# A change to a kernel

A Trainium2 kernel in raw Bass. Each change is traced through the code before it is run; then its result is given, and at the end why.

## The inputs

From the reference program:

~~~python
kernel_name = 'mk_gnn_ffn_d1_gnn_r8_116ae7'
~~~

The reference program's inputs, by name, type and shape:

~~~text
x: float32 [6250, 256]
src: int32 [100000]
dst: int32 [100000]
edge_attr_3: float32 [100000, 3]
L0_gnn_W: float32 [256, 256]
L0_gnn_a_src: float32 [8, 32]
L0_gnn_a_dst: float32 [8, 32]
L0_gnn_edge_W: float32 [256, 3]
L0_gnn_edge_b: float32 [256]
L0_gnn_bias: float32 [256]
L0_ffn_Wr: float32 [256, 8]
L0_ffn_br: float32 [8]
L0_ffn_ln_g: float32 [8, 256]
L0_ffn_ln_b: float32 [8, 256]
L0_ffn_W1: float32 [8, 256, 1024]
L0_ffn_b1: float32 [8, 1024]
L0_ffn_W2: float32 [8, 1024, 256]
L0_ffn_b2: float32 [8, 256]
~~~

## The kernel

This version passes the check below. Parts that the changes do not touch are left out, as marked.

~~~python
from contextlib import ExitStack
import concourse.bass as bass
from concourse import mybir
F32 = mybir.dt.float32
I32 = mybir.dt.int32
ALU = mybir.AluOpType
ACT = mybir.ActivationFunctionType
AX = mybir.AxisListType
ds = bass.ds
P = 128
N, IN, H, D, EF, E = 6250, 256, 8, 32, 3, 100000
X, HID, TOPK = 8, 1024, 2
HD = H * D
KH = IN // P
HW = H * (D + 1)
HS = HD + H
J = -(-N // P)
# ... lines 18 to 20 left out
U = 2
UE = U * P
CS = 8
CT = CS * U
SLOTS = -(-(-(-E // UE) + J - 1) // CS) * CS
PAIRS = SLOTS - J + 1
T = PAIRS * U
NCH = SLOTS // CS
EP = T * P
R = 8
SG = -(-SLOTS // P)
TS = SLOTS * U
HALVES = 2 * NCH
RING, RENC, HJ, OH, OT = 18, 5, 4, 4, 3
LAG = 2 * CS
# ... lines 36 to 43 left out
assert GROUPS * GT == J and SLOTS % CS == 0 and RING % 2 == 0
# ... lines 45 to 50 left out
ACC_WORDS = J * HS
# ... lines 52 to 65 left out
def merge_stats(nc, dve, st, mv, turn, merged, var_made):
# ... lines 67 to 70 left out
    nc.vector.tensor_tensor(mv[:, 1, :], mv[:, 1, :], mv[:, 1, :], ALU.mult).then_inc(merged, 1)
    nc.vector.tensor_scalar(mv[:, 4, :], mv[:, 0, :], 0.5, None, ALU.mult)
    dve.wait_ge(merged, turn * 4 + 4)
    nc.vector.scalar_tensor_tensor(mv[:, 3, :], mv[:, 1, :], IN / 4.0, mv[:, 2, :], ALU.mult, ALU.add).then_inc(var_made, 1)
def prepare(nc, c, d):
    with ExitStack() as ctx:
# ... lines 77 to 86 left out
        class Region:
            def __init__(self, start, end):
                self.at, self.end = start, end
            def take(self, n, rows=slice(0, P)):
# ... lines 91 to 93 left out
        work, lists = Region(H_AT + J * HS, ACC_AT), Region(ACC_AT, REST_AT)
        row = slice(0, 1)
# ... lines 96 to 99 left out
        rhs_h = work.take(KH * HS).rearrange("p (k n) -> p k n", k=KH)
        zeros = work.take(UE)
# ... lines 102 to 112 left out
        dst_rows, src_rows, rel, src_f, ea_rows = (lists.take(SG * n).rearrange("p (g e) -> p g e", g=SG) for n in (UE, UE, UE, UE, (EF + 1) * UE))
        link = lists.take(SG * UE)
# ... lines 115 to 118 left out
        pairs = dict(k=U)
        dst_pairs, src_pairs, ea_pairs = (table.rearrange("(s k) e -> s (k e)", **pairs) for table in (d.dst_rows, d.src_rows, d.ea_rows))
        ps = c.psum
# ... lines 122 to 125 left out
        bank = lambda k: 2 if k == GT - 1 else k % 2
        block = ctx.enter_context(nc.Block())
        @block.gpsimd
        def _(pool):
            ia = dict(allow_small_or_imprecise_dtypes=True)
            pool.iota(c.iota_row[:, :], [[1, P]], base=0, channel_multiplier=0, **ia).then_inc(consts_made, 1)
            pool.iota(c.iota_p[:, :], [[0, 1]], base=0, channel_multiplier=1, **ia).then_inc(consts_made, 1)
# ... lines 133 to 146 left out
        def _(sp):
            with nc.allow_non_contiguous_dma(reason="last target of each edge pair"):
                sp.dma_start(hi_row.bitcast(I32), dst_pairs.rearrange("s e -> e s")[UE - 1:UE, :]).then_inc(hi_loaded, 16)
# ... lines 150 to 162 left out
            def tables(n):
                i, k0, k1 = cuts[n]
                sp.wait_ge(h_copied, i * GT + k1 + 2)
                sp.dma_start(d.h_tab[(i * GT + k0) * P:(i * GT + k1) * P, :].rearrange("(k p) n -> p k n", p=P),
                             h_all[:, (i * GT + k0) * HS:(i * GT + k1) * HS].rearrange("p (k n) -> p k n", k=k1 - k0)).then_inc(rows_stored, 16)
            def attributes(g):
                of = ea_rows[:, g, :].rearrange("p (k f e) -> p k f e", k=U, f=EF + 1)
                to = d.ea_slots[:, g * P:(g + 1) * P, :].rearrange("f p (k e) -> p k f e", k=U)
                for k in range(U):
# ... lines 172 to 185 left out
            with nc.allow_non_contiguous_dma(reason="last target of the slot before"):
                sp.dma_start(prev, d.rel[0:SG * P, UE - 1:UE].rearrange("(g p) e -> p (g e)", p=P)).then_inc(prev_loaded, 16)
            tables(4)
            sp.wait_ge(links_made, 3)
            sp.dma_start(d.link.rearrange("(g p k) e -> p g (k e)", p=P, k=U), link.rearrange("p (g e) -> p g e", g=SG)).then_inc(c.links_stored, 16)
# ... lines 191 to 195 left out
        def _(act):
# ... lines 197 to 199 left out
            for k in range(KH):
                act.dma_start(rhs_h[:, k, 0:HD], d.WT[k * P:(k + 1) * P, :]).then_inc(w_loaded, 16)
            for r in range(4):
                heads = d.ew.rearrange("f (h d) -> f h d", d=D + 1)[:, r % 2 * 4:r % 2 * 4 + 4, 0:D]
                act.dma_start(c.ew[32 * r:32 * r + EF + 1, :].rearrange("f (h d) -> f h d", d=D), heads).then_inc(small_loaded, 16)
# ... lines 205 to 212 left out
            def take_xT(i, k):
                act.wait_ge(xT_made, i * GT + (k + 1))
                act.wait_ge(h_made, i * GT + (k + 1))
                nc.scalar.copy(xT[:, bank(k), :], ps[:, XT + bank(k), 0:IN]).then_inc(xT_copied, 1)
            def take_h(i, k):
                act.wait_ge(h_made, i * GT + (k + 3))
                nc.scalar.copy(h_all[:, ds((i * GT + k) * HS, HS)], ps[:, HB + bank(k), 0:HS]).then_inc(h_copied, 1)
            def turn_back(q):
                act.wait_ge(turned, q + 1)
                to = c.nrel[:, q * 4 * P:(q + 1) * 4 * P].rearrange("p (g s k) -> p g k s", s=P, k=U)
                of = ps[:, VAL + q, 0:4 * P].rearrange("p (g k s) -> p g k s", s=P, k=U)
# ... lines 224 to 240 left out
        def _(pe):
# ... lines 242 to 254 left out
            def turn(i, k):
                pe.wait_ge(xn_made, i * GT + (k + 1))
                pe.wait_ge(xT_copied, i * GT + (k + 1))
                for m in range(KH):
                    last = nc.tensor.transpose(ps[:, XT + bank(k), m * P:(m + 1) * P], xn[:, k, m * P:(m + 1) * P], c.ident[:, :])
                last.then_inc(xT_made, 1)
            def project(i, k):
                pe.wait_ge(xT_copied, i * GT + (k + 3))
                pe.wait_ge(h_copied, i * GT + (k + 1))
                for m in range(KH):
                    last = nc.tensor.matmul(ps[:, HB + bank(k), 0:HS], xT[:, bank(k), m * P:(m + 1) * P], rhs_h[:, m, :],
                                            start=(m == 0), stop=(m == KH - 1))
                last.then_inc(h_made, 1)
            def turn_list(n, rows, made):
                pe.wait_ge(made, 1)
                for q in range(2):
                    if n:
                        pe.wait_ge(turned_back, q + 1)
                    for m in range(4):
                        last = nc.tensor.transpose(ps[:, VAL + q, m * P:(m + 1) * P], rows[:, 2 * q + m // U, m % U * P:(m % U + 1) * P], c.ident[:, :])
# ... lines 275 to 289 left out
        def _(dve):
# ... lines 291 to 293 left out
            nc.vector.tensor_scalar(c.ident[:, :], c.iota_row[:, :], c.iota_p[:, :], None, ALU.is_equal).then_inc(c.consts_ready, 1)
            nc.vector.tensor_scalar(c.tri[:, :], c.iota_row[:, :], c.iota_p[:, :], None, ALU.is_gt).then_inc(c.consts_ready, 1)
            nc.vector.tensor_scalar(p_by32.bitcast(I32), p_int.bitcast(I32), 5, None, ALU.logical_shift_right).then_inc(derived, 1)
            nc.vector.tensor_scalar(p_by8.bitcast(I32), p_int.bitcast(I32), 3, None, ALU.logical_shift_right).then_inc(derived, 1)
            nc.vector.tensor_scalar(c.low_t[:, :], low_row[0:H, :], c.iota_p[0:H, :], None, ALU.is_equal)
# ... lines 299 to 302 left out
            nc.vector.scalar_tensor_tensor(p_low, p_by8_f, -float(H), c.iota_p[:, :], ALU.mult, ALU.add).then_inc(derived, 1)
            nc.vector.tensor_scalar(c.block_ones[:, :], bo_row, p_by32_f, None, ALU.is_equal)
            nc.vector.tensor_scalar(c.tile_mask[:, :], c.iota_row[:, 0:CT], p_by8_f, None, ALU.is_equal)
            dve.wait_ge(derived, 5)
            nc.vector.tensor_scalar(c.low[:, :], c.iota_row[:, 0:H], p_low, None, ALU.is_equal)
# ... lines 308 to 322 left out
            def normalise(i, k):
                if i:
                    dve.wait_ge(xT_made, (i - 1) * GT + (k + 1))
                nc.vector.tensor_scalar(xn[:, k, :], x_all[:, (i * GT + k) * IN:(i * GT + k + 1) * IN], mv[:, 4, k:k + 1],
                                        rs[:, k:k + 1], ALU.subtract, ALU.mult).then_inc(xn_made, 1)
            tiles = rel.rearrange("p g (k e) -> p (g k) e", k=U)
            links = link.rearrange("p (t e) -> p t e", e=P)
            def targets_and_sources():
                dve.wait_ge(tiles_gathered, 16 * 3 * SG)
                dve.wait_ge(j_made, 2)
                nc.vector.tensor_tensor(rel, dst_rows.bitcast(I32), j_col.unsqueeze(2).to_broadcast([P, SG, UE]), ALU.subtract).then_inc(rel_made, 1)
                nc.vector.tensor_copy(src_f, src_rows.bitcast(I32)).then_inc(src_made, 1)
            def same_node():
                dve.wait_ge(rel_made, 1)
                nc.vector.tensor_tensor(links[:, :, 1:P], tiles[:, :, 1:P], tiles[:, :, 0:P - 1], ALU.is_equal).then_inc(links_made, 1)
                nc.vector.memset(links[:, :, 0:1], -BIG).then_inc(links_made, 1)
                for q in range(1, 4):
                    nc.vector.tensor_tensor(ends[:, :, q], rel[:, :, (0, 0, P - 1, P)[q]], rel[:, :, (0, P - 1, P, UE - 1)[q]], ALU.is_equal).then_inc(ends_same, 1)
                dve.wait_ge(links_made, 2)
                nc.vector.tensor_scalar(links[:, :, 1:P], links[:, :, 1:P], -0.5, 2 * BIG, ALU.add, ALU.mult).then_inc(links_made, 1)
            def turn_back(q):
                dve.wait_ge(turned, 2 + q + 1)
                to = c.src[:, q * 4 * P:(q + 1) * 4 * P].rearrange("p (g s k) -> p g k s", s=P, k=U)
                of = ps[:, VAL + q, 0:4 * P].rearrange("p (g k s) -> p g k s", s=P, k=U)
# ... lines 347 to 356 left out
            nc.vector.tensor_copy(rhs_h[:, :, HD:HS], ps[:, WA, 0:KH * H].rearrange("p (k h) -> p k h", k=KH)).then_inc(wa_copied, 1)
# ... lines 358 to 375 left out
            nc.vector.tensor_scalar(j_col_i.bitcast(I32), j_col, float(HS), None, ALU.mult).then_inc(t_made, 1)
            nc.vector.tensor_scalar(j_col, j_col, float(P), None, ALU.mult).then_inc(j_made, 1)
# ... lines 378 to 393 left out
def load_words(nc, row, engine):
    _, values = nc.values_load_multi_w_load_instructions(
        row, engines=(engine,), min_val=0, max_val=(J - 1) * HS,
        skip_runtime_bounds_check_because="t(s) is capped at PAIRS - 1, and s - t(s) lies from 0 to J - 1 as targets lie below N")
    return values
def edges(nc, c, d):
    with ExitStack() as ctx:
        (hd_done, enc_done, red_done, agg_done, back_done, turned, chained, spread, factored, flipped) = semaphores(
            nc, ctx, "g_hd", "g_enc", "g_red", "g_agg", "g_back", "g_turned", "g_chained", "g_spread", "g_factored", "g_flipped")
        (hj_made, relu_done, square_made, oh_made, red_taken, leaky_made, factor_made, exp_made, ex_made, first_kept) = semaphores(
            nc, ctx, "g_hj", "g_relu", "g_square", "g_oh", "g_redtaken", "g_leaky", "g_factor", "g_exp", "g_ex", "g_first")
        (oht_made, prod_made, msg_made, acc_made, alpha_made, scanned, ends_made, chain_scanned, fall_made,
         joined, shifted, diag_made, scale_made, rescaled, cleared, ends_listed) = semaphores(
            nc, ctx, "g_oht", "g_prod", "g_msg", "g_acc", "g_alpha", "g_scanned", "g_ends", "g_cscanned", "g_fall",
            "g_joined", "g_shifted", "g_diag", "g_scale", "g_rescaled", "g_cleared", "g_endl")
        gathered = semaphores(nc, ctx, *[f"g_gat{k}" for k in range(GATS)])
        rel_loaded = semaphores(nc, ctx, *[f"g_rel{b}" for b in range(OT)])
        ea_loaded = semaphores(nc, ctx, "g_ea0", "g_ea1")
        link_loaded = semaphores(nc, ctx, "g_link0", "g_link1")
        h_all = c.h_all
        acc = c.acc
        at, end = H_AT + J * HS, ACC_AT
        def take(n, rows=slice(0, P)):
            nonlocal at
            at += n
            assert at <= end
            return c.arena[rows, at - n:at]
        renc = take(RENC * 2 * 512).rearrange("p (b x e) -> p b x e", b=RENC, x=2)
        oht = take(OT * 4 * UE).rearrange("p (b e) -> p b e", b=OT)
        ea = take(2 * 512).rearrange("p (b e) -> p b e", b=2)
        hj = take(HJ * HD).rearrange("p (b n) -> p b n", b=HJ)
        assert at >= XB_AT + XB * GT * IN
        rows = take(RING * U * HS).rearrange("p (r k n) -> p r k n", r=RING, k=U)
        at, end = REST_AT, ARENA
        oh = take(OH * UE).rearrange("p (b k n) -> p b k n", b=OH, k=U)
        red = take(512)
        alpha, leaky, fwd, top, ex = (take(P) for _ in range(5))
        link = take(2 * (P + 1)).rearrange("p (b e) -> p b e", b=2)
        by_tile, picks = take(2 * CT), take(2 * CT)
        scale = take(H)
        first = take(2)
        heads = slice(0, H)
        chain_link = take(2 * (2 * CT + 1), heads).rearrange("p (b e) -> p b e", b=2)
        c_fwd = take(2 * 2 * CT, heads).rearrange("p (b e) -> p b e", b=2)
        c_top = take(2 * CT, heads)
        fall, diag = take(1, heads), take(H, heads)
        ps = c.psum
        ENC, HDT, AGG, SM = 0, 4, 6, 7
        TAIL = SLOTS - LAG
        sums_bank = lambda a: HDT if a > TAIL and (a - TAIL) % 2 else AGG
        ends = top[:, 0:P:P - 1]
        block = ctx.enter_context(nc.Block())
        def parts(ch):
            cut = min(CS, RING - ch * CS % RING)
            return [(0, cut)] + ([(cut, CS)] if cut < CS else [])
        def ring(ch, u0, u1):
            r0 = (ch * CS + u0) % RING
            return rows[:, r0:r0 + u1 - u0, :, :].rearrange("p r k n -> p (r k) n")
        @block.gpsimd
        def _(pool):
            pool.wait_ge(c.rows_stored, 16 * (GROUPS + 1))
            for s in range(SLOTS):
                half = s // 4
                if s % 4 == 0 and half >= 2:
                    pool.wait_ge(gathered[(half - 2) % GATS], ((half - 2) // GATS + 1) * 4 * U * 16)
                if s >= RING:
                    pool.wait_ge(agg_done, s - RING + 1)
                for k in range(U):
                    pool.indirect_dma_start(rows[:, s % RING, k, :], None, d.h_tab[:, :],
                                            bass.IndirectOffsetOnAxis(ap=c.src[:, s * U + k:s * U + k + 1], axis=0)).then_inc(gathered[half % GATS], 16)
        @block.sync
        def _(sp):
            def targets(half):
                if half >= OT:
                    sp.wait_ge(hd_done, 4 * (half - OT + 1))
                    sp.wait_ge(first_kept, (half - OT) // 2 + 1)
                sp.dma_start(oht[:, half % OT, :].rearrange("p (s e) -> p s e", e=UE), d.rel[1 + half * 4:1 + half * 4 + 4, :].partition_broadcast(P)
                             ).then_inc(rel_loaded[half % OT], 16)
            def attributes(half):
                if half >= 2:
                    sp.wait_ge(enc_done, half - 1)
                for r in range(4):
                    y = half * 4 + r // 2 * 2
                    sp.dma_start(ea[32 * r:32 * r + EF + 1, half % 2, :].rearrange("p (s e) -> p s e", e=UE), d.ea_slots[:, y:y + 2, :]
                                 ).then_inc(ea_loaded[half % 2], 16)
            def links(ch):
                if ch >= 2:
                    sp.wait_ge(shifted, ch - 1)
                sp.dma_start(link[:, ch % 2, 0:P], d.link[ch * CT:(ch + 1) * CT, :].unsqueeze(1).to_broadcast([CT, H, P])).then_inc(link_loaded[ch % 2], 16)
                sp.dma_start(chain_link[:, ch % 2, 0:2 * CT], d.ends[ch * 2 * CT:(ch + 1) * 2 * CT].partition_broadcast(H)).then_inc(link_loaded[ch % 2], 16)
            sp.wait_ge(c.lists_stored, 16 * U * SG)
            attributes(0)
# ... lines 486 to 494 left out
            for half in range(2, HALVES):
                attributes(half)
                if half + 1 < HALVES:
                    targets(half + 1)
                if half % 2 and half // 2 + 1 < NCH:
                    links(half // 2 + 1)
            sp.wait_ge(hd_done, SLOTS)
            sp.wait_ge(alpha_made, 2 * NCH)
            for b in range(XB):
                sp.dma_start(c.x2[b], d.x[b * GT * P:(b + 1) * GT * P, :].rearrange("(k p) i -> p k i", p=P)).then_inc(c.x_loaded[b], 16)
            w1 = c.arena[:, W1_AT:W1_AT + W1_WORDS].rearrange("p (k e n) -> p k e n", k=KH, e=X)
            for e in range(X):
                sp.dma_start(w1[:, :, e, :], d.W1[e].rearrange("(k p) n -> p k n", p=P)).then_inc(c.w1_loaded, 16)
        @block.scalar
        def _(act):
            def node_rows(s, js):
                if s >= HJ:
                    act.wait_ge(hd_done, (s - HJ) // 2 * 2 + 2)
                nc.scalar.copy(hj[:, s % HJ, :], h_all[:, ds(js[s % CS], HD)]).then_inc(hj_made, 1)
            def relu(g):
                half, y = divmod(g, 2)
                act.wait_ge(enc_done, half + 1)
                if g >= RENC:
                    act.wait_ge(red_done, (g - RENC) // 4 + 1)
                nc.scalar.activation(renc[:, g % RENC, :, :], ps[:, ENC + 2 * y:ENC + 2 * y + 2, :], ACT.Relu).then_inc(relu_done, 1)
            def one_hot(a):
                if a >= OH:
                    act.wait_ge(agg_done, a - OH + 1)
                for k in range(U):
                    nc.scalar.activation(oh[:, a % OH, k, :], c.iota_row[:, :], ACT.Square, bias=c.nrel[:, a * U + k:a * U + k + 1]).then_inc(square_made, 1)
                act.wait_ge(square_made, U * (a + 1))
                nc.scalar.activation(oh[:, a % OH, :, :], oh[:, a % OH, :, :], ACT.Relu, bias=c.ones[:, 0:1], scale=-1.0).then_inc(oh_made, 1)
            def first_edge(ch):
                act.wait_ge(oht_made, 2 * ch + 1)
                nc.scalar.copy(first[:, ch % 2:ch % 2 + 1], oht[:, 2 * ch % OT, 0:1]).then_inc(first_kept, 1)
            def sums(ch):
                act.wait_ge(red_done, ch + 1)
                nc.scalar.copy(red, ps[:, SM, :]).then_inc(red_taken, 1)
            def by_head(ch):
                act.wait_ge(turned, ch + 1)
                nc.scalar.copy(leaky, ps[:, SM, 0:P]).then_inc(leaky_made, 1)
            def factor(ch):
                act.wait_ge(fall_made, ch + 1)
                nc.scalar.activation(fall, fall, ACT.Exp).then_inc(factor_made, 1)
            def exponent(ch):
                act.wait_ge(shifted, ch + 1)
                nc.scalar.activation(ex, ex, ACT.Exp).then_inc(exp_made, 1)
            def weights(ch):
                act.wait_ge(flipped, ch + 1)
                for n, (u0, u1) in enumerate(parts(ch)):
                    last = nc.scalar.copy(ring(ch, u0, u1)[:, :, HD:HS], ps[:, SM, P + u0 * U * H:P + u1 * U * H].rearrange("p (t h) -> p t h", h=H))
                last.then_inc(ex_made, 1)
            js = load_words(nc, c.slot_j[0:1, 0:CS], mybir.EngineType.Activation)
            node_rows(0, js)
            node_rows(1, js)
            for i in range(NCH + 2):
                for k in range(CS):
                    s, a, ch = CS * i + k, CS * i + k - LAG, i - 1
                    if 0 <= ch < NCH:
                        if k == 1:
                            sums(ch)
                        if k == 3:
                            by_head(ch)
                        if k == 5:
                            factor(ch)
                        if k == 6:
                            exponent(ch)
                        if k == 7:
                            weights(ch)
                    if i < NCH:
                        if k in (0, 2, 4, 6):
                            relu(4 * i + k // 2)
                        if k == 1:
                            first_edge(i)
                    if s + 2 < SLOTS:
                        if (s + 2) % CS == 0:
                            js = load_words(nc, c.slot_j[0:1, s + 2:s + 2 + CS], mybir.EngineType.Activation)
                        node_rows(s + 2, js)
                    if 0 <= a + 2 < SLOTS:
                        one_hot(a + 2)
        @block.tensor
        def _(pe):
            def encode(half):
                pe.wait_ge(ea_loaded[half % 2], (half // 2 + 1) * 4 * 16)
                pe.wait_ge(relu_done, 2 * half) if half else None
                for r in range(4):
                    rows_r = slice(32 * r, 32 * r + EF + 1)
                    last = nc.tensor.matmul(ps[:, ENC + r, :], c.ew[rows_r, :], ea[rows_r, half % 2, :], start=True, stop=True)
                last.then_inc(enc_done, 1)
            def expand(s):
                half, u = divmod(s // 2 * 2, 4)
                x = s % 2
                if u == 0 and x == 0:
                    pe.wait_ge(oht_made, half + 1)
                if x == 0:
                    pe.wait_ge(hj_made, s + 2)
                if s >= 2:
                    pe.wait_ge(prod_made, s - 1)
                for y in range(2):
                    last = nc.tensor.matmul(ps[:, HDT + x, y * UE:(y + 1) * UE], hj[:, (s // 2 * 2 + y) % HJ, x * P:(x + 1) * P],
                                            oht[:, half % OT, (u + y) * UE:(u + y + 1) * UE], start=True, stop=True)
                last.then_inc(hd_done, 1)
            def reduce(ch):
                pe.wait_ge(prod_made, CS * (ch + 1))
                if ch:
                    pe.wait_ge(ex_made, ch)
                for x in range(2):
                    for g in range(4):
                        last = nc.tensor.matmul(ps[32 * g:32 * g + 32, SM, :], c.block_ones[:, x * 32:(x + 1) * 32], renc[:, (4 * ch + g) % RENC, x, :],
                                                start=(x == 0), stop=(x == 1))
                last.then_inc(red_done, 1)
            def aggregate(a):
                pe.wait_ge(oh_made, a + 1)
                pe.wait_ge(msg_made, a + 1)
                if a:
                    pe.wait_ge(acc_made, a if a <= TAIL else a - 1)
                if a == TAIL + 1:
                    pe.wait_ge(prod_made, SLOTS)
                for k in range(U):
                    last = nc.tensor.matmul(ps[:, sums_bank(a), 0:HS], oh[:, a % OH, k, :], rows[:, a % RING, k, :], start=(k == 0), stop=(k == U - 1))
                last.then_inc(agg_done, 1)
            def to_edges(ch):
                pe.wait_ge(red_taken, ch + 1)
                for m in range(4):
                    last = nc.tensor.transpose(ps[:, SM, m * P:(m + 1) * P], red[:, m * P:(m + 1) * P], c.ident[:, :])
                last.then_inc(back_done, 1)
            def to_heads(ch):
                pe.wait_ge(alpha_made, 2 * ch + 2)
                nc.tensor.transpose(ps[:, SM, 0:P], alpha, c.ident[:, :]).then_inc(turned, 1)
            def chain(ch):
                pe.wait_ge(ends_made, ch + 1)
                nc.tensor.matmul(ps[0:H, SM, 0:2 * CT], c.low[:, :], by_tile, start=True, stop=True).then_inc(chained, 1)
            def join(ch):
                pe.wait_ge(chain_scanned, 2 * ch + 2)
                nc.tensor.matmul(ps[:, SM, 0:2 * CT], c.low_t[:, :], c_top, start=True, stop=True).then_inc(spread, 1)
            def factors(ch):
                pe.wait_ge(diag_made, ch + 1)
                nc.tensor.matmul(ps[:, SM, 0:H], c.ones[0:H, :], diag, start=True, stop=True).then_inc(factored, 1)
            def to_rows(ch):
                pe.wait_ge(exp_made, ch + 1)
                pe.wait_ge(scale_made, ch + 1)
                nc.tensor.transpose(ps[:, SM, P:2 * P], ex, c.ident[:, :]).then_inc(flipped, 1)
            encode(0)
            for i in range(NCH + 2):
                for k in range(CS):
                    s, a, ch = CS * i + k, CS * i + k - LAG, i - 1
                    now = 0 <= ch < NCH
                    if i < NCH:
                        expand(s)
                    if 0 <= a < SLOTS:
                        aggregate(a)
                    if now:
                        if k == 0:
                            reduce(ch)
                        if k == 1:
                            to_edges(ch)
                        if k == 2:
                            to_heads(ch)
                        if k == 3:
                            chain(ch)
                        if k == 4:
                            join(ch)
                        if k == 5:
                            factors(ch)
                        if k == 6:
                            to_rows(ch)
                    if i < NCH and k == 3:
                        encode(2 * i + 1)
                    if i + 1 < NCH and k == 7:
                        encode(2 * i + 2)
        @block.vector
# ... lines 666 to 672 stand in the diff
                dve.wait_ge(hd_done, s + 1)
                part = renc[:, g % RENC, x, :]
                nc.vector.scalar_tensor_tensor(part, part, c.a_dst[:, x:x + 1], ps[:, HDT + x, :], ALU.add, ALU.mult).then_inc(prod_made, 1)
            def message(a):
# ... lines 677 to 684 stand in the diff
                    dve.wait_ge(c.links_stored, 32)
                    dve.wait_ge(c.rel_stored, 16)
                    dve.wait_ge(ends_listed, 2)
                n = ACC_WORDS // CS
                nc.vector.memset(acc[:, k * n:(k + 1) * n], 0.0).then_inc(cleared, 1)
            def take_sums(a, js):
                if a == 0:
                    dve.wait_ge(cleared, 3 + CS)
                dve.wait_ge(agg_done, a + 1)
                if a:
                    dve.wait_ge(acc_made, a)
                if a % CS == 0 and a:
                    dve.wait_ge(rescaled, 2 * (a // CS))
                a_j = acc[:, ds(js[a % CS], HS)]
                nc.vector.tensor_tensor(a_j, a_j, ps[:, sums_bank(a), 0:HS], ALU.add).then_inc(acc_made, 1)
            def logits(ch):
                dve.wait_ge(back_done, ch + 1)
                for half in (2 * ch, 2 * ch + 1):
                    dve.wait_ge(gathered[half % GATS], (half // GATS + 1) * 4 * U * 16)
                sums = ps[:, SM, :].rearrange("p (m g r h) -> p g m r h", m=4, g=4, r=4)
                for u0, u1 in parts(ch):
                    g0, g1 = u0 // 2, u1 // 2
                    last = nc.vector.tensor_tensor(alpha[:, g0 * 4 * H:g1 * 4 * H].rearrange("p (g m h) -> p g m h", m=4, h=H), sums[:, g0:g1, :, 0, :],
                                                   ring(ch, u0, u1)[:, :, HD:HS].rearrange("p (g m) h -> p g m h", m=4), ALU.add)
                last.then_inc(alpha_made, 1)
                dve.wait_ge(alpha_made, 2 * ch + 1)
                nc.vector.scalar_tensor_tensor(alpha, alpha, 0.2, alpha, ALU.mult, ALU.max).then_inc(alpha_made, 1)
            def running_max(values, ch, n):
                b = ch % 2
                nc.vector.tensor_tensor_scan(fwd, link[:, b, 0:P], values, -BIG, ALU.min, ALU.max).then_inc(scanned, 1)
                dve.wait_ge(scanned, 4 * ch + n + 1)
                nc.vector.tensor_tensor_scan(top[:, ::-1], link[:, b, 1:P + 1][:, ::-1], fwd[:, ::-1], -BIG, ALU.min, ALU.max).then_inc(scanned, 1)
                dve.wait_ge(scanned, 4 * ch + n + 2)
            def tile_ends(ch):
                dve.wait_ge(leaky_made, ch + 1)
                dve.wait_ge(link_loaded[ch % 2], (ch // 2 + 1) * 32)
                running_max(leaky, ch, 0)
                nc.vector.tensor_tensor(by_tile.rearrange("p (t q) -> p t q", q=2), c.tile_mask[:, :].unsqueeze(2).to_broadcast([P, CT, 2]),
                                        ends.unsqueeze(1).to_broadcast([P, CT, 2]), ALU.mult).then_inc(ends_made, 1)
            def chain_tiles(ch):
                b = ch % 2
                before = c_fwd[:, 1 - b, 2 * CT - 1:2 * CT]
                dve.wait_ge(chained, ch + 1)
                nc.vector.tensor_tensor_scan(c_fwd[:, b, :], chain_link[:, b, 0:2 * CT], ps[0:H, SM, 0:2 * CT], before, ALU.min, ALU.max).then_inc(chain_scanned, 1)
# ... lines 729 to 735 left out
            def shift(ch):
                dve.wait_ge(spread, ch + 1)
                nc.vector.tensor_tensor(picks.rearrange("p (q t) -> p q t", q=2), ps[:, SM, 0:2 * CT].rearrange("p (t q) -> p q t", q=2),
                                        c.tile_mask[:, :].unsqueeze(1).to_broadcast([P, 2, CT]), ALU.mult).then_inc(joined, 1)
# ... lines 740 to 743 left out
                nc.vector.tensor_tensor(ex, leaky, top, ALU.subtract).then_inc(shifted, 1)
            def fall_factors(ch):
                dve.wait_ge(factor_made, ch + 1)
                eye = c.ident[0:H, 0:H]
                nc.vector.scalar_tensor_tensor(diag, eye, fall, eye, ALU.mult, ALU.subtract).then_inc(diag_made, 1)
            def node_scale(ch):
                dve.wait_ge(factored, ch + 1)
                dve.wait_ge(first_kept, ch + 1)
                nc.vector.tensor_scalar(scale, ps[:, SM, 0:H], first[:, ch % 2:ch % 2 + 1], 1.0, ALU.mult, ALU.add).then_inc(scale_made, 1)
            def rescale(ch, j):
                dve.wait_ge(scale_made, ch + 1)
                dve.wait_ge(acc_made, CS * ch)
                a_j = acc[:, ds(j, HD)].rearrange("p (h f) -> p h f", h=H)
                nc.vector.tensor_tensor(a_j, a_j, scale.unsqueeze(2).to_broadcast([P, H, D]), ALU.mult).then_inc(rescaled, 1)
                d_j = acc[:, ds(j + HD, H)]
                nc.vector.tensor_tensor(d_j, d_j, scale, ALU.mult).then_inc(rescaled, 1)
            nc.vector.memset(link[:, :, P:P + 1], -BIG).then_inc(cleared, 1)
            nc.vector.memset(chain_link[:, :, 2 * CT:2 * CT + 1], -BIG).then_inc(cleared, 1)
            nc.vector.memset(c_fwd, -BIG).then_inc(cleared, 1)
            select(0)
            select(1)
            dve.wait_ge(c.prev_loaded, 16)
            nc.vector.tensor_tensor(c.ends[:, :, 0], c.prev, c.rel[:, :, 0], ALU.is_equal).then_inc(ends_listed, 1)
            dve.wait_ge(ends_listed, 1)
            nc.vector.tensor_scalar(c.ends, c.ends, -0.5, 2 * BIG, ALU.add, ALU.mult).then_inc(ends_listed, 1)
            dve.wait_ge(cleared, 3)
            for i in range(NCH + 2):
                for k in range(CS):
                    s, a, ch = CS * i + k, CS * i + k - LAG, i - 1
                    now = 0 <= ch < NCH
                    if 0 <= a - 1 < SLOTS:
                        if k == 1:
                            js = load_words(nc, c.slot_j[0:1, a - 1:a - 1 + CS], mybir.EngineType.DVE)
                        take_sums(a - 1, js)
                    if now:
                        if k == 2:
                            logits(ch)
                        if k == 3:
                            tile_ends(ch)
                        if k == 4:
                            chain_tiles(ch)
                        if k == 5:
                            shift(ch)
                            fall_factors(ch)
                        if k == 6:
                            node_scale(ch)
                    if k == 0 and 1 <= ch - 1 < NCH:
                        j = load_words(nc, c.slot_j[0:1, CS * (ch - 1):CS * (ch - 1) + 1], mybir.EngineType.DVE)[0]
                        rescale(ch - 1, j)
                    if 0 < s <= SLOTS:
                        product(s - 1)
                    if 0 <= a + 1 < SLOTS:
                        message(a + 1)
                    if i == 1:
                        clear_sums(k)
                    if k == 1 and 1 <= i < NCH:
                        select(2 * i + 1)
                    if k == 7 and i + 1 < NCH:
                        select(2 * i + 2)
            take_sums(SLOTS - 1, js)
def attend(nc, c, d):
    with ExitStack() as ctx:
        (den_step, biased, mean_made, x2_made, stats, merged, var_made, sd_made, scale_made, xn_made, xT_made, xT_copied, logits_made, logits_copied) = semaphores(
            nc, ctx, "t_den", "t_biased", "t_mean", "t_x2", "t_stats", "t_merged", "t_var", "t_sd", "t_scale", "t_xn", "t_xT", "t_xTc", "t_lg", "t_lgc")
        x_loaded = c.x_loaded
        x2_stored, xn_stored = semaphores(nc, ctx, *[f"t_x2st{b}" for b in range(XB)]), semaphores(nc, ctx, "t_xnst0", "t_xnst1")
        acc = c.acc
        logits = c.arena[:, LOGITS_AT:LOGITS_AT + J * X]
        GW = GT * IN
        at, end = XB_AT + XB * GT * IN, XB_END
        def take(n):
            nonlocal at
            at += n
            assert at <= end
            return c.arena[:, at - n:at]
        x2 = c.x2
        xn = take(2 * GW).rearrange("p (b k i) -> p b k i", b=2, k=GT)
        xT = take(3 * IN).rearrange("p (b i) -> p b i", b=3)
        st = take(GT * 6).rearrange("p (k s) -> p k s", k=GT)
        mv = take(5 * GT).rearrange("p (s k) -> p s k", k=GT)
        sd, rs, shift = (take(2 * GT).rearrange("p (s k) -> p s k", s=2) for _ in range(3))
        den = take(J * H).rearrange("p (k h) -> p k h", k=J)
        eps2 = take(1)
        at, end = REST_AT, LOGITS_AT
        att = take(GW)
        l_scale = take(J)
        ps = c.psum
        LG = 3
        bank = lambda n: n % 3
        block = ctx.enter_context(nc.Block())
        def group(i):
            return slice(i * GT * P, (i + 1) * GT * P)
        @block.sync
        def _(sp):
            def load(i):
                sp.dma_start(x2[i % XB], d.x[group(i), :].rearrange("(k p) i -> p k i", p=P)).then_inc(x_loaded[i % XB], 16)
            for e in range(W2_LATE, X):
                sp.dma_start(c.w2[:, e], d.W2[e].rearrange("(h p) n -> p h n", p=P)).then_inc(c.w2_loaded, 16)
            for i in range(GROUPS):
                sp.wait_ge(x2_made, i + 1)
                sp.dma_start(d.out[group(i), :].rearrange("(k p) i -> p k i", p=P), x2[i % XB]).then_inc(x2_stored[i % XB], 16)
                if i and i - 1 + XB < GROUPS:
                    sp.wait_ge(x2_stored[(i - 1) % XB], 16 * ((i - 1) // XB + 1))
# ... lines 847 to 851 left out
        def _(act):
# ... lines 853 to 858 left out
            def take_xT(n):
# ... lines 860 to 862 left out
                nc.scalar.copy(xT[:, bank(n), :], ps[:, bank(n), 0:IN]).then_inc(xT_copied, 1)
# ... lines 864 to 879 left out
        def _(pe):
            def turn(n):
# ... lines 882 to 885 left out
                for m in range(KH):
                    last = nc.tensor.transpose(ps[:, bank(n), m * P:(m + 1) * P], xn[:, i % 2, k, m * P:(m + 1) * P], c.ident[:, :])
# ... lines 888 to 901 left out
        def _(dve):
            sums = acc.rearrange("p (k n) -> p k n", n=HS)
            def shares(n, k0, k1):
                nc.vector.tensor_scalar(den[:, k0:k1, :], sums[:, k0:k1, HD:HS], 1e-10, None, ALU.max).then_inc(den_step, 1)
                dve.wait_ge(den_step, 2 * n + 1)
                nc.vector.reciprocal(den[:, k0:k1, :], den[:, k0:k1, :]).then_inc(den_step, 1)
            def add_bias(i):
                dve.wait_ge(x_loaded[i % XB], 16 * (i // XB + 1))
                nc.vector.tensor_tensor(x2[i % XB], x2[i % XB], c.gnn_bias[:, :].unsqueeze(1).to_broadcast([P, GT, IN]), ALU.add).then_inc(biased, 1)
            def mean_of_rows(i):
# ... lines 912 to 914 left out
                nc.vector.tensor_tensor(att.rearrange("p (k h f) -> p k h f", k=GT, h=H), sums[:, i * GT:(i + 1) * GT, 0:HD].rearrange("p k (h f) -> p k h f", h=H),
                                        den[:, i * GT:(i + 1) * GT, :].unsqueeze(3).to_broadcast([P, GT, H, D]), ALU.mult).then_inc(mean_made, 1)
# ... lines 917 to 927 left out
            def scales(i):
# ... lines 929 to 933 left out
                nc.vector.tensor_tensor(shift[:, 0, :], mv[:, 4, :], rs[:, 1, :], ALU.mult).then_inc(scale_made, 1)
                nc.vector.tensor_tensor(l_scale[:, i * GT:(i + 1) * GT], sd[:, 1, :], rs[:, 0, :], ALU.mult).then_inc(scale_made, 1)
                dve.wait_ge(scale_made, 4 * i + 2)
                nc.vector.tensor_scalar(shift[:, 0, :], shift[:, 0, :], -1.0, None, ALU.mult).then_inc(scale_made, 1)
# ... lines 938 to 952 left out
            nc.vector.tensor_tensor(jx(logits), jx(ps[:, LG, 0:J * X]), l_scale.unsqueeze(2).to_broadcast([P, J, X]), ALU.mult).then_inc(logits_copied, 1)
            dve.wait_ge(logits_copied, 1)
            nc.vector.tensor_tensor(jx(logits), jx(logits), c.br[:, :].unsqueeze(1).to_broadcast([P, J, X]), ALU.add).then_inc(logits_copied, 1)
            dve.wait_ge(logits_copied, 2)
def route(nc, c, d):
    with ExitStack() as ctx:
# ... lines 959 to 968 left out
        same, score_, oh1, oh2, rest, total, before, tile_of = (take(C) for _ in range(8))
# ... lines 970 to 976 left out
        over_x = lambda ap: ap.unsqueeze(2).to_broadcast([P, J, X])
        over_j = lambda ap: ap.unsqueeze(1).to_broadcast([P, J, X])
# ... lines 979 to 990 left out
        ps = c.psum
# ... lines 992 to 1034 left out
        def _(dve):
            def choose(values, top, pick, onehot, n):
                nc.vector.tensor_reduce(top, jx(values), AX.X, ALU.max).then_inc(step, 1)
                dve.wait_ge(step, n + 1)
                nc.vector.tensor_tensor(jx(same), jx(values), over_x(top), ALU.is_equal).then_inc(step, 1)
                dve.wait_ge(step, n + 2)
                nc.vector.tensor_tensor(jx(score_), jx(same), over_j(rev), ALU.mult).then_inc(step, 1)
# ... lines 1042 to 1044 left out
                nc.vector.tensor_tensor(jx(onehot), over_j(rev), over_x(pick), ALU.is_equal).then_inc(step, 1)
# ... lines 1046 to 1048 left out
            nc.vector.scalar_tensor_tensor(rest, oh1, -3.0e38, logits, ALU.mult, ALU.add).then_inc(step, 1)
# ... lines 1050 to 1058 left out
            nc.vector.tensor_tensor(gate2, gap, gate1, ALU.mult).then_inc(step, 1)
            dve.wait_ge(ranks, 1)
            for e in range(X):
                nc.vector.tensor_tensor_scan(before[:, e:C:X], c.ones[:, 0:J], ps[:, 1, e:C:X], 0.0, ALU.mult, ALU.add).then_inc(step, 1)
# ... lines 1063 to 1067 left out
            nc.vector.tensor_tensor(m, count.unsqueeze(2).to_broadcast([P, X, J]), tile_start.unsqueeze(1).to_broadcast([P, X, J]),
# ... lines 1069 to 1072 left out
            nc.vector.tensor_tensor_scan(upto, c.ones[:, 0:X], tiles, 0.0, ALU.mult, ALU.add).then_inc(step, 1)
# ... lines 1074 to 1076 left out
            nc.vector.tensor_tensor(u, tile_id.unsqueeze(2).to_broadcast([P, XS_TILES, X]), upto.unsqueeze(1).to_broadcast([P, XS_TILES, X]),
                                    ALU.is_ge).then_inc(step, 1)
            dve.wait_ge(step, 31)
            nc.vector.tensor_scalar(offset, offset, float(P), None, ALU.mult).then_inc(step, 1)
# ... lines 1081 to 1086 left out
            nc.vector.tensor_tensor(oh1, oh1, before, ALU.mult).then_inc(step, 1)
            nc.vector.tensor_tensor(oh2, oh2, before, ALU.mult).then_inc(step, 1)
# ... lines 1089 to 1093 left out
            nc.vector.tensor_scalar(token_here, tile_start, c.iota_p[:, :], None, ALU.add).then_inc(list_step, 1)
            nc.vector.tensor_scalar(pad, c.iota_p[:, :], float(TOPK), float(TOPK * NP + 1), ALU.mult, ALU.add).then_inc(list_step, 1)
            dve.wait_ge(list_step, 3)
            nc.vector.tensor_scalar(tile_i.bitcast(I32), c.place_i[:, :], 7, None, ALU.logical_shift_right).then_inc(list_step, 1)
            for k in range(TOPK):
                nc.vector.tensor_scalar(value[:, k * J:(k + 1) * J], token_here, float(TOPK), float(k + 1), ALU.mult, ALU.add).then_inc(list_step, 1)
# ... lines 1100 to 1102 left out
            nc.vector.scalar_tensor_tensor(row_no, tile_no, -float(P), place, ALU.mult, ALU.add).then_inc(list_step, 1)
            dve.wait_ge(list_step, 8)
            dve.wait_ge(iotas, 4)
            for i in range(COLS // ROWS):
                cols = slice(i * ROWS, (i + 1) * ROWS)
                if i >= 2:
                    dve.wait_ge(picked, (i - 1) * ROWS)
                nc.vector.tensor_tensor(in_tile[:, i % 2], columns.unsqueeze(1).to_broadcast([P, ROWS, LIST_TILES]),
                                        tile_no[:, cols].unsqueeze(2).to_broadcast([P, ROWS, LIST_TILES]), ALU.is_equal).then_inc(tiles_made, 1)
                if i >= 2:
                    dve.wait_ge(listed, (i - 1) * ROWS)
                nc.vector.tensor_tensor(in_row[:, i % 2], c.iota_row[:, :].unsqueeze(1).to_broadcast([P, ROWS, P]),
                                        row_no[:, cols].unsqueeze(2).to_broadcast([P, ROWS, P]), ALU.is_equal).then_inc(rows_made, 1)
            dve.wait_ge(listed, COLS)
            nc.vector.tensor_scalar(unused, ps[:, 2, 0:LIST_TILES], 0.0, pad, ALU.is_equal, ALU.mult).then_inc(list_step, 1)
# ... lines 1118 to 1130 left out
def experts(nc, c, d):
    with ExitStack() as ctx:
# ... lines 1133 to 1140 left out
        def take(n, rows=slice(0, P)):
# ... lines 1142 to 1154 left out
        ps = c.psum
# ... lines 1156 to 1204 left out
        def _(pe):
            def turn_rows(b):
                for m in range(KH):
                    last = nc.tensor.transpose(ps[:, XT + b, m * P:(m + 1) * P], xt[:, b, m * P:(m + 1) * P], c.ident[:, :])
# ... lines 1209 to 1217 left out
            nc.tensor.transpose(ps[:, DOWN, 0:X * HC], c.b1_rows, c.ident[0:X * HC, 0:X * HC]).then_inc(b1_turned, 1)
# ... lines 1219 to 1277 left out
        def _(dve):
# ... lines 1279 to 1283 left out
            def scale(b, e):
                for m in range(KH):
                    last = nc.vector.tensor_scalar(xT[:, b, m * P:(m + 1) * P], ps[:, XT + b, m * P:(m + 1) * P], c.ln_g[:, m, ds(e, 1)],
                                                   c.ln_b[:, m, ds(e, 1)], ALU.mult, ALU.add)
# ... lines 1288 to 1298 left out
            def tile(i, b, prepare_next=True):
# ... lines 1300 to 1315 left out
                nc.vector.tensor_scalar(y[:, b, :], y[:, b, :], gate[:, b:b + 1], None, ALU.mult).then_inc(y_made, 1)
# ... lines 1317 to 1323 left out
def program(nc, d):
    c = Chip()
    with ExitStack() as ctx:
# ... lines 1327 to 1329 left out
        c.psum = ctx.enter_context(nc.psum_tensor("psum", [P, 8, 512], F32))
        c.iota_row = sb("iota_row", [P, P])
        c.iota_p = sb("iota_p", [P, 1])
        c.ident = sb("ident", [P, P])
# ... lines 1334 to 1336 left out
        c.h_all = c.arena[:, H_AT:H_AT + J * HS]
# ... lines 1338 to 1348 left out
        c.src = sb("src", [P, SG * UE], I32)
        c.nrel = sb("nrel", [P, SG * UE])
        c.slot_j = sb("slot_j", [1, SG * P], I32)
        c.gnn_bias = sb("gnn_bias", [P, HD])
# ... lines 1353 to 1365 left out
        d.h_tab = nc.dram_tensor("h_tab", [NP, HS], F32)
        d.slot_j = nc.dram_tensor("slot_j_list", [SG * P], I32)
        d.rel = nc.dram_tensor("rel_list", [1 + SG * P, UE], F32)
        d.link = nc.dram_tensor("link_list", [SG * P * U, P], F32).ap()
        d.ends = nc.dram_tensor("end_list", [SG * P * 4], F32).ap()
        d.ea_slots = nc.dram_tensor("ea_slots", [EF + 1, SG * P, UE], F32)
# ... lines 1372 to 1375 left out
def kernel(**inputs):
# ... lines 1377 to 1387 left out
    a_bd = np.zeros((H, D, 2, H), f)
# ... lines 1389 to 1391 left out
    ew = np.zeros((EF + 1, H, D + 1), f)
    ew[:EF, :, :D] = np.asarray(inputs["L0_gnn_edge_W"]).T.reshape(EF, H, D)
    ew[EF, :, :D] = np.asarray(inputs["L0_gnn_edge_b"]).reshape(H, D)
    ew[EF, :, D] = 1.0
    arrays = {
        "x": x, "src_rows": src.reshape(T, P), "src_cols": np.concatenate([src.reshape(T, P).T, np.zeros((P, R), np.int32)], axis=1), "dst_rows": dst.reshape(T, P),
        "ea_rows": ea.reshape(EF + 1, T, P).swapaxes(0, 1).reshape(T, (EF + 1) * P), "W": W, "WT": W.T, "a_bd": a_bd.reshape(HD, 2 * H), "ew": ew.reshape(EF + 1, HW),
# ... lines 1399 to 1413 left out
~~~

## The check

Each version is built for the chip and then run in the instruction-level simulator with its race detector on. The run must end, and the outputs must be finite and agree with the reference within bounds. A version can fail by a data race, a semaphore race, a deadlock, NaN or inf, wrong values, a read of memory that it has not written, or a refusal by the build. The simulator fills memory that was never written with NaN and refuses most reads of bytes that still belong to an earlier tile.

## Change 1, to the kernel above

~~~diff
--- before.py
+++ after.py
@@ -666,7 +666,10 @@
         def _(dve):
             def select(half):
                 dve.wait_ge(rel_loaded[half % OT], (half // OT + 1) * 16)
-                nc.vector.tensor_scalar(oht[:, half % OT, :], oht[:, half % OT, :], c.iota_p[:, :], None, ALU.is_equal).then_inc(oht_made, 1)
+                for u in range(0, 4, 2):
+                    part = oht[:, half % OT, u * UE:(u + 2) * UE]
+                    last = nc.vector.tensor_scalar(part, part, c.iota_p[:, :], None, ALU.is_equal)
+                last.then_inc(oht_made, 1)
             def product(s):
                 g, x = divmod(s, 2)
                 dve.wait_ge(relu_done, g + 1)
@@ -677,8 +680,10 @@
                 if a % CS == 0:
                     dve.wait_ge(ex_made, a // CS + 1)
                 part = rows[:, a % RING, :, :]
-                nc.vector.tensor_tensor(part[:, :, 0:HD].rearrange("p k (h f) -> p k h f", h=H), part[:, :, 0:HD].rearrange("p k (h f) -> p k h f", h=H),
-                                        part[:, :, HD:HS].unsqueeze(3).to_broadcast([P, U, H, D]), ALU.mult).then_inc(msg_made, 1)
+                for k in range(U):
+                    by_head = part[:, k, 0:HD].rearrange("p (h f) -> p h f", h=H)
+                    last = nc.vector.tensor_tensor(by_head, by_head, part[:, k, HD:HS].unsqueeze(2).to_broadcast([P, H, D]), ALU.mult)
+                last.then_inc(msg_made, 1)
             def clear_sums(k):
                 if k == 0:
                     dve.wait_ge(c.lists_stored, 16 * U * SG)
~~~

### Trace

1. The diff, hunk by hunk.
 - Hunk one, `select(half)`: one in-place `tensor_scalar` over a whole `oht` slot becomes two, over column blocks `u*UE:(u+2)*UE` for u = 0 and 2. `oht_made` now comes from the second only.
 - Hunk two, `message(a)`: one in-place product over both pairs of a `rows` slot becomes one per k in 0, 1. `msg_made` now comes from the second only.

2. Sizes. UE = 256, and `oht` is taken as `OT * 4 * UE`, so a slot has 1024 columns. u = 0 gives 0:512 and u = 2 gives 512:1024. The two blocks cover the slot once, with no overlap and no gap. For E = 100000 and J = 49, SLOTS = 440, NCH = 55 and HALVES = 110.

3. Counts for `oht_made`. Each `select` still adds one. `expand` waits `half + 1`; `first_edge(ch)` waits `2 * ch + 1`. Half 0 gives 1, half 55 gives 56, and half 109 gives 110. No threshold moves.

4. Does the first block have cover, given that its instruction carries no increment? Its readers are `expand` at u = 0 on TensorE, columns 0:512, and `first_edge`, which reads `oht[:, 2 * ch % OT, 0:1]` on ScalarE. Both wait on the second block's increment. The Trainium skill's PSUM page says that VectorE queues are strict FIFO and that an engine-attached update fires on that instruction's completion. The VectorE page adds that a next op may start before the earlier pipe is empty, so this is an order of one pipe, not a fence for a read on the same engine. No VectorE read of `oht` follows before the increment. The same form stands in `logits`: at ch = 2, `16 % 18` leaves a cut of 2, so two `tensor_tensor` pieces write `alpha`, `last.then_inc(alpha_made, 1)` signals both, and the next op reads all of `alpha` after its wait. Completion of the last piece therefore covers the first.

5. Can the next DMA overwrite a block still in work? `targets(half)` waits `hd_done` at `4 * (half - OT + 1)` and `first_kept`. For half 3 that is `hd_done` 4 and `first_kept` 1. `hd_done` 4 needs `expand(0)` to `expand(3)`, all of them behind `oht_made` 1, hence behind both blocks. On the other side, `dve.wait_ge(rel_loaded[half % OT], ...)` stands ahead of both blocks. Closed by the `hd_done` wait.

6. Shapes in `message`. `part = rows[:, a % RING, :, :]` is [128, 2, 264]. `part[:, k, 0:HD]` is [128, 256], rearranged to [128, 8, 32]. `part[:, k, HD:HS]` is [128, 8]; `unsqueeze(2)` gives [128, 8, 1], broadcast to [P, H, D]. All three operands agree. Both inputs lie in SBUF from partition 0, so no start-quadrant mismatch arises. One dimension fewer than before is in use.

7. Does splitting disturb the in-place product? k = 0 writes words 0:256 of pair 0 and reads 256:264 of pair 0; k = 1 touches pair 1 only. The two instructions share no byte, so the absence of a wait between them is harmless. The weights columns are read, never written, by either.

8. Inputs of `message`. At a = 0, `ex_made` 1 is required; `weights(0)` writes HD:HS for the whole chunk and increments after its last copy. In a middle chunk, a = 16 waits `ex_made` 3; `weights(2)` has two parts and `last.then_inc`. The feature columns come from gathers, which `logits(ch)` waited for on VectorE through `gathered[...]`. These waits sit above both pieces.

9. Consumers of `msg_made`. `aggregate(a)` waits `a + 1` and reads `rows[:, a % RING, k, :]` for both k. One increment per a gives 1 at a = 0, 221 at a = 220, and 440 at a = 439. The first piece is covered as in step 4: the second completes later in the same pipe. Ring reuse waits `agg_done` at `s - RING + 1`, behind that read.

10. Names. `last`, `part`, `u`, `k` and `by_head` are locals of their functions. The ScalarE `by_head(ch)` lives in another block function, so it is not shadowed. Each loop runs at least once, so `last` is bound.

11. Neighbours on VectorE. `select` and `message` sit beside `product`, `take_sums` and `clear_sums`, which write `renc` and `acc`, not these slots. No wait was removed.

12. Weighing. The riskiest new access is the uncounted first piece, read on TensorE by `aggregate` and `expand`; `last.then_inc(msg_made, 1)` and `last.then_inc(oht_made, 1)` close it through in-order VectorE completion. Coverage and counts are unchanged, and the shapes agree, so the forecast is that the version passes.

Verdict before the run: it passes the check (chance of passing: 96 in 100).

### Result

The version passed the check. It also gave the right result on a Trainium2 chip.

## Why change 1 passed

A near version failed with a data race:

~~~text
PsumBankConflict: PSUM bank conflict (core 0): Activation READ(psum) and the earlier DVE READ(psum) both use PSUM bank 6, partitions 0-31, and nothing orders them: the earlier instruction is DVE instruction #237 and engine Activation is only synchronized with DVE instructions through #232.
Prior Instruction I-18717 : DVE TensorTensor wait:S[g_flipped]>=1 out=[dt.float32@arena_set+23176:[[48424, 128], [264, 2], [1, 256]]] in=[dt.float32@arena_set+23176:[[48424, 128], [264, 2], [1, 256]], dt.float32@psum_set+3336:[[4096, 128], [1, 16], [0, 32]]] op=AluOpType.mult  update:S[g_msg]++1
[cut]
~~~

From that version to this one (the hunks that bear on the fault; 6 others are left out):

~~~diff
--- before.py
+++ after.py
@@ -544,5 +543,5 @@
                 act.wait_ge(flipped, ch + 1)
                 for n, (u0, u1) in enumerate(parts(ch)):
-                    last = nc.scalar.copy(ring(ch, u0, u1)[:, :, HD:HS], ps[:, AGG, HS + u0 * U * H:HS + u1 * U * H].rearrange("p (t h) -> p t h", h=H))
+                    last = nc.scalar.copy(ring(ch, u0, u1)[:, :, HD:HS], ps[:, SM, P + u0 * U * H:P + u1 * U * H].rearrange("p (t h) -> p t h", h=H))
                 last.then_inc(ex_made, 1)
             js = load_words(nc, c.slot_j[0:1, 0:CS], mybir.EngineType.Activation)
@@ -637,8 +634,5 @@
                 pe.wait_ge(exp_made, ch + 1)
                 pe.wait_ge(scale_made, ch + 1)
-                if ch:
-                    pe.wait_ge(msg_made, CS * ch)
-                    pe.wait_ge(ex_made, ch)
-                nc.tensor.transpose(ps[:, AGG, EXP], ex, c.ident[:, :]).then_inc(flipped, 1)
+                nc.tensor.transpose(ps[:, SM, P:2 * P], ex, c.ident[:, :]).then_inc(flipped, 1)
             encode(0)
             for i in range(NCH + 2):
@@ -682,9 +679,10 @@
             def message(a):
                 if a % CS == 0:
-                    dve.wait_ge(flipped, a // CS + 1)
+                    dve.wait_ge(ex_made, a // CS + 1)
                 part = rows[:, a % RING, :, :]
-                share = ps[:, AGG, HS + a % CS * U * H:HS + (a % CS + 1) * U * H].rearrange("p (k h) -> p k h", k=U)
-                nc.vector.tensor_tensor(part[:, :, 0:HD].rearrange("p k (h f) -> p k h f", h=H), part[:, :, 0:HD].rearrange("p k (h f) -> p k h f", h=H),
-                                        share.unsqueeze(3).to_broadcast([P, U, H, D]), ALU.mult).then_inc(msg_made, 1)
+                for k in range(U):
+                    by_head = part[:, k, 0:HD].rearrange("p (h f) -> p h f", h=H)
+                    last = nc.vector.tensor_tensor(by_head, by_head, part[:, k, HD:HS].unsqueeze(2).to_broadcast([P, H, D]), ALU.mult)
+                last.then_inc(msg_made, 1)
             def clear_sums(k):
                 if k == 0:
~~~

The near version's `message` multiplied by `share`, a view of PSUM bank AGG (offset 3336 = 6 × 512 + 264), after waiting only on `flipped`. `weights` on ScalarE also waited on `flipped` and copied from the same bank, so one increment released both readers. The message prints the VectorE read in full, waiting on g_flipped and updating g_msg; the Activation read is cut, and is likely that copy. The message says nothing orders them. The deciding rule is the Trainium skill's PSUM rule that two engines must not touch one bank and quadrant together, reads against reads included.

Here both halves differ. `weights` copies from `ps[:, SM, P + u0 * U * H:...]`, bank 7. `message` waits `dve.wait_ge(ex_made, a // CS + 1)` and takes the weights from `part[:, k, HD:HS]` in SBUF. Of the printed `edges` accesses, AGG keeps `aggregate` writing and `take_sums` reading, tied by `agg_done` and `acc_made`. Splitting the product adds no PSUM access.

The split could most easily have broken at the uncounted first pieces. `last` sits on the later instruction of the same VectorE queue, and the two pieces share no byte. The near version on a chip: not run.

The trace in hindsight. Step 8 decided the input side, with the `ex_made` wait above both pieces; steps 4 and 9 decided the output side. Recounted: SLOTS 440, NCH 55, HALVES 110, a cut of 2 at ch = 2, `ex_made` 3 at a = 16, `msg_made` 221 and 440 all hold.

One false step: step 4, "No VectorE read of `oht` follows before the increment". The second `tensor_scalar` itself reads `oht`, columns 512:1024, before its increment; it is safe because the first wrote 0:512.

The pass on simulator and chip agrees with the increment on the later piece sufficing. Step 6 placed both inputs in SBUF but did not name bank 6, the near version's fault.

To carry over. When one VectorE product is split and only the last piece increments, check that the pieces are disjoint and the input wait precedes both. If an operand lies in PSUM, also check that no other engine reads that bank on the same wake-up.
